# A change to a kernel

A Trainium2 kernel in raw Bass. Each change is traced through the code before it is run; then its result is given, and at the end why.

## The inputs

From the reference program:

~~~python
kernel_name = 'mk_vit_tower_d1_tok_img768_r4_3ce28e'
~~~

The reference program's inputs, by name, type and shape:

~~~text
x: float32 [64, 3, 64, 64]
L0_tok_gamma: float32 [3840]
L0_tok_beta: float32 [3840]
L0_tok_W: float32 [3840, 192]
L0_tok_b: float32 [192]
L0_attn_W_qkv: float32 [192, 576]
L0_attn_b_qkv: float32 [576]
L0_attn_W_proj: float32 [192, 192]
L0_attn_b_proj: float32 [192]
L0_attn_W_gp: float32 [192, 49]
L0_attn_alpha: float32 []
L0_ffn_v_w: float32 [192]
L0_ffn_v_b: float32 []
L0_ffn_gate_w: float32 [192, 8]
L0_ffn_gate_b: float32 [8]
L0_ffn_w1: float32 [8, 192, 768]
L0_ffn_b1: float32 [8, 768]
L0_ffn_w2: float32 [8, 768, 192]
L0_ffn_b2: float32 [8, 192]
L0_ffn_out_w: float32 [2, 192]
L0_ffn_out_b: float32 [192]
L0_ffn_bk_scale: float32 [192]
~~~

## The kernel

This version passes the check below. Parts that the changes do not touch are left out, as marked.

~~~python
from contextlib import ExitStack
import concourse.bass as bass
from concourse import mybir
F32 = mybir.dt.float32
F32R = mybir.dt.float32r
BF16 = mybir.dt.bfloat16
I32 = mybir.dt.int32
U32 = mybir.dt.uint32
ACT = mybir.ActivationFunctionType
ALU = mybir.AluOpType
AX = mybir.AxisListType
P = 128
IMAGES, PLACES, D = 64, 16, 192
TOKENS = IMAGES * PLACES
TILES = TOKENS // P
HALF = TILES // 2
RING = 4
SPLIT = 2
HT = HALF * P
LO = 128
HI = D - LO
SHIFTS = 5
FEATURES = 3840
CHUNKS = 8
INNER = 6
EDGE = 96
CROWS = [P] * INNER + [EDGE] * 2
GROUPS = 49
VG = D + GROUPS
E, F = 8, 768
FC = F // P
FH = F // 2
TOP = 2
BLOCKS = (TOP * TOKENS - E) // P + E
BCOLS = BLOCKS + 1
FAR = 2 * TOP * TOKENS
RAW = 2
BR = 96
EPS = 1e-5
SCALE = float(D) ** -0.5
C_ID, C_DIAG, C_TRI, C_ONE = 0, 128, 256, 384
C_MULT = 512
C_EXP = C_MULT + CHUNKS
C_THR = C_EXP + E
C_RESET = C_THR + E
C_BLK = C_RESET + E * TILES
C_BLK128 = C_BLK + BCOLS
C_TILE = C_BLK128 + BCOLS
C_PART = C_TILE + TOP * TILES
C_OFF = C_PART + 1
C_ALL = C_OFF + P
def tower(nc, pixels, mult_w, edge_w, gammas_betas, tok_b, wqkv, wpg, b_proj, alpha, gate, w1, bias1, w2, b2, spec_w, bk,
          consts, out):
    hn2_rows = nc.dram_tensor("hn2_rows", (TOKENS, D), F32, kind="Internal").ap()
    y_rows = nc.dram_tensor("y_rows", (TOP * TOKENS, D), F32, kind="Internal").ap()
    with ExitStack() as ctx:
        def sb(name, shape, dt=F32):
            return ctx.enter_context(nc.sbuf_tensor(name, shape, dt))
        def sem(name):
            return ctx.enter_context(nc.semaphore(name))
        bank = [ctx.enter_context(nc.psum_tensor(f"bank{i}", [P, 512], F32)) for i in range(5, 8)]
        psT = ctx.enter_context(nc.psum_tensor("psT", [P, 4, 512], F32))
        psE = ctx.enter_context(nc.psum_tensor("psE", [P, 512], F32))
        b0, b1, b2k, b3 = (psT[:, i, :] for i in range(4))
        b4 = psE[:, :]
        b5, b6, b7 = (t[:, :] for t in bank)
        cst = sb("cst", [P, C_ALL])
        sizes = [2 * TOKENS, TOKENS, 2 * D, CHUNKS * (D + 1), SHIFTS * D, SHIFTS * D, TILES * D, D]
        with nc.sbuf_tensor("X", [P, CHUNKS, TOKENS], F32) as X, nc.sbuf_tensor("early", [P, sum(sizes)], F32) as early:
# ... lines 70 to 72 left out
        raw = shared[:, 0:RAW * F].rearrange("p (a f) -> p a f", a=RAW)
        w1bh = sb("w1bh", [P, E, F], F32R)
        w1ah = sb("w1ah", [P, E, F], F32R)
# ... lines 76 to 80 left out
        part = [early[:, starts[i]:starts[i + 1]] for i in range(len(sizes))]
# ... lines 82 to 122 left out
        hT = qk[:, 1, 0:F].rearrange("p (c n) -> p c n", n=P)
# ... lines 124 to 138 left out
        vT = sb("vT", [TILES, P])
        lg = sb("lg", [P, TILES, E])
        gate_st = sb("gate_st", [P, 3, TILES])
        pr = sb("pr", [P, TILES, E])
        m8 = sb("m8", [P, TILES, 8])
        i8 = sb("i8", [P, TILES, 8], U32)
        cw = sb("cw", [P, TOP, TILES])
        idxf = sb("idxf", [P, TOP, TILES])
        oh = sb("oh", [P, TOP, TILES, E])
        ohp = sb("ohp", [P, TOP, TILES, E])
        M = sb("M", [P, TILES, E])
# ... lines 150 to 154 left out
        slots = sb("slots", [P, 3, TOP * TILES])
        sloti = sb("sloti", [P, 2, TOP * TILES], I32)
        gidr = sb("gidr", [P, BCOLS], I32)
        offb = sb("offb", [P, P], BF16)
        offs = sb("offs", [P, TOP * TILES], BF16)
        JH, JB = TOP * TILES * P // 2, TOP * TILES * BCOLS
        ohoff = shared[:, 0:JH].bitcast(BF16).rearrange("p (r n) -> p r n", n=P)
        ohblk = shared[:, JH:JH + JB].rearrange("p (r n) -> p r n", n=BCOLS)
        tabr = shared[:, JH + JB:JH + 2 * JB].bitcast(BF16).rearrange("p (r a n) -> p r a n", a=2, n=BCOLS)
        tab = sb("tab", [P, 5, BCOLS])
        gid = sb("gid", [P, BCOLS], I32)
        sid = sb("sid", [P, BCOLS], I32)
        cur = sb("cur", [P, 2], I32)
# ... lines 168 to 170 left out
        nblk = sb("nblk", [1, 2], I32)
# ... lines 172 to 179 left out
        add = sb("add", [P, PLACES, 2])
        ch = sb("ch", [P, PLACES, 2])
        chj = sb("chj", [P, PLACES, 2])
        chd = sb("chd", [P, 2, PLACES])
        back = sb("back", [IMAGES, PLACES, 2])
        z = sb("z", [IMAGES, 2, PLACES])
        zz = sb("zz", [IMAGES, 4, PLACES])
        xg = sb("xg", [P, D])
        xah = sb("xah", [P, P], F32R)
        xal = sb("xal", [P, P], F32R)
        xbb = sb("xbb", [P, P], F32R)
        xbh = sb("xbh", [P, P], F32R)
        ysb = sb("ysb", [P, D])
# ... lines 193 to 196 left out
        ident = cst[:, C_ID:C_ID + P]
        diag = cst[:, C_DIAG:C_DIAG + P]
        ones = cst[:, C_ONE:C_ONE + P]
        half = [slice(0, HALF), slice(HALF, TILES)]
        cols = [slice(0, HT), slice(HT, TOKENS)]
        names = """s_cst s_gb s_tokb s_qkv s_wp s_bpr s_alpha s_gate s_b2 s_sw d_b1 d_bias s_w2 s_bk
            v_weff a_sq v_chain p_chain p_prod p_acc pe_w t_sum t_bias v_bias v_h p_hb pe_hT a_hT pe_qk av_qk a_q v_qk pe_vg a_vp a_gelu
            v_gsub a_gexp v_gw pe_gwT a_gwT pe_wvT a_wvT pe_wg a_wg
            pe_s pe_gw v_csub a_cexp v_A pe_AT a_AT pe_o v_h1 d_hn2 pe_h2T v_hT pe_gate v_v pe_vT a_vT d_v
            v_lsub a_lexp v_M pe_rank v_tabr pe_tab v_tab v_emap p_ones a_sig v_sig v_comb pe_combT v_feat d_feat v_sw
            a_combT d_gather pe_xT a_xh pe_up0 pe_up1 a_ge pe_hgT v_hgT pe_y v_y d_scatter pe_base v_base
            d_yb0 d_yb1 d_yb2 d_yb3 v_out d_out p_gidx p_sidx p_pass p_col v_sq p_done p_hi p_lo p_b1 v_xl v_cmul a_Aw a_hn v_nmr v_offs p_off v_hnb a_off v_var a_sd""".split()
        S = {n: sem(n) for n in dict.fromkeys(names)}
        d_x = [sem(f"d_x{c}") for c in range(CHUNKS)]
        d_raw = [sem(f"d_raw{i}") for i in range(RAW)]
# ... lines 212 to 214 left out
        def _(sp):
            sp.dma_start(cst[:, :], consts).then_inc(S["s_cst"], 16)
            sp.dma_start(gb[:, :, :, :], gammas_betas).then_inc(S["s_gb"], 16)
            for c in range(CHUNKS):
# ... lines 219 to 255 left out
            def second_weights(e):
                sp.dma_start(w2s[:, e * FC:(e + 1) * FC, :],
                             w2[e].rearrange("(c p) d -> p c d", p=P)).then_inc(S["s_w2"], 16)
# ... lines 259 to 285 left out
        def _(pool):
# ... lines 287 to 318 left out
            pool.tensor_tensor(colsum, weff[:, 0, 0:D], weff[:, 1, 0:D], ALU.add).then_inc(S["p_col"], 1)
# ... lines 320 to 322 left out
                pool.tensor_tensor(colsum[0:k], colsum[0:k], weff[0:k, c, 0:D], ALU.add).then_inc(S["p_col"], 1)
# ... lines 324 to 331 left out
            pool.tensor_copy(b1h[:, :], b1r[:, :]).then_inc(S["p_b1"], 1)
            pool.wait_ge(S["p_b1"], 1)
            pool.tensor_tensor(b1l[:, :], b1r[:, :], b1h[:, :].bitcast(F32), ALU.subtract).then_inc(S["p_b1"], 1)
# ... lines 335 to 339 left out
            for c in range(2 * E):
                e = c % E
                if c > 0:
                    pool.wait_ge(S["p_lo"], c)
                pool.wait_ge(d_raw[c % RAW], 32 * (c // RAW + 1))
                hi = (w1ah if c < E else w1bh)[:, e, :]
                pool.tensor_copy(hi, raw[:, c % RAW, :]).then_inc(S["p_hi"], 1)
                pool.wait_ge(S["p_hi"], c + 1)
                k = P if c < E else HI
                pool.tensor_tensor((w1al if c < E else w1bl)[0:k, e, :], raw[0:k, c % RAW, :],
                                   hi[0:k].bitcast(F32), ALU.subtract).then_inc(S["p_lo"], 1)
            pool.wait_ge(S["pe_o"], 2)
            pool.wait_ge(S["p_lo"], 2 * E)
            pool.memset(feat[:, :], 1.0).then_inc(S["p_ones"], 1)
            pool.wait_ge(S["v_tab"], 1)
            pool.wait_ge(S["v_emap"], 1)
            pool.wait_ge(S["d_hn2"], 32)
            m = pool.value_load(nblk[0:1, 1:2], min_val=TOP * TOKENS // P - 2, max_val=BLOCKS - 2)
            last_row = pool.to_reg(TOP * TOKENS - 1)
            def gather(b):
                pool.tensor_copy(cur[:, 0:1], gid[:, bass.ds(b, 1)]).then_inc(S["p_gidx"], 1)
                pool.wait_ge(S["p_gidx"], b + 1)
                pool.sem_inc(S["p_pass"], 1)
                pool.indirect_dma_start(xg[:, :], None, hn2_rows,
                                        bass.IndirectOffsetOnAxis(cur[:, 0:1], 0)
                                        ).then_inc(S["d_gather"], 16)
            def scatter(b):
                pool.wait_ge(S["v_y"], b + 1)
                pool.sem_inc(S["p_pass"], 1)
                pool.tensor_copy(cur[:, 1:2], sid[:, bass.ds(b, 1)]).then_inc(S["p_sidx"], 1)
                pool.wait_ge(S["p_sidx"], b + 1)
                pool.sem_inc(S["p_pass"], 1)
                pool.indirect_dma_start(y_rows, bass.IndirectOffsetOnAxis(cur[:, 1:2], 0), ysb[:, :], None,
                                        bounds_check=last_row, oob_is_err=False
                                        ).then_inc(S["d_scatter"], 16)
            gather(0)
            for b in range(1, 3):
                pool.wait_ge(S["pe_xT"], b)
                gather(b)
            with pool.Fori(0, m) as i:
                pool.wait_ge(S["pe_xT"], i + 3)
                pool.sem_inc(S["p_pass"], 1)
                gather(i + 3)
                scatter(i)
            scatter(m)
            scatter(m + 1)
            pool.wait_ge(S["d_scatter"], m * 16 + 32)
            pool.sem_inc(S["p_done"], 1)
        @block.scalar
        def _(act):
# ... lines 390 to 395 left out
            act.wait_ge(S["v_var"], 1)
            act.activation(st[:, 6, :], st[:, 5, :], ACT.Sqrt).then_inc(S["a_sd"], 1)
            def deviation(f, turn):
                act.wait_ge(S["v_var"], turn)
                act.activation(sd[:, half[f]], var[:, half[f]], ACT.Sqrt).then_inc(S["a_sd"], 1)
            def norm_rows(src, f):
                for t in range(f * HALF + SPLIT, (f + 1) * HALF):
                    act.activation(hn[:, t, :], src[:, t, :], ACT.Identity, bias=nmr[:, t:t + 1],
                                   scale=rstd[:, t:t + 1]).then_inc(S["a_hn"], 1)
            act.wait_ge(S["pe_wvT"], 1)
            act.activation(wvTa[:, :], b7[:, 0:D + 1], ACT.Copy).then_inc(S["a_wvT"], 1)
            act.activation(wvTb[:, :], b7[0:HI, 256:256 + D + 1], ACT.Copy).then_inc(S["a_wvT"], 1)
            act.wait_ge(S["pe_wg"], 1)
            act.activation(wga[:, :], b7[:, 0:VG], ACT.Copy).then_inc(S["a_wg"], 1)
            act.activation(wgb[:, :], b7[0:HI + 1, 256:256 + VG], ACT.Copy).then_inc(S["a_wg"], 1)
            for f in range(2):
                deviation(f, f + 2)
                act.wait_ge(S["v_nmr"], f + 1)
                norm_rows(h, f)
            for f in range(2):
                act.wait_ge(S["pe_hT"], f + 1)
                act.activation(hnTa[:, cols[f]], (b7, b4)[f], ACT.Copy).then_inc(S["a_hT"], 1)
            for f in range(2):
                act.wait_ge(S["pe_qk"], 3 * f + 1)
                act.activation(q0[:, cols[f]], b0, ACT.Copy).then_inc(S["a_q"], 1)
                act.wait_ge(S["pe_qk"], 3 * f + 2)
                act.activation(k0[:, cols[f]], b1, ACT.Copy).then_inc(S["a_q"], 1)
                act.wait_ge(S["pe_vg"], f + 1)
                act.activation(gw[:, half[f], :].rearrange("p (a b) g -> p a b g", b=2), vg[:, :, :, D:VG],
                               ACT.Gelu).then_inc(S["a_gelu"], 1)
                act.activation(vp[:, half[f], :].rearrange("p (a b) g -> p a b g", b=2), vg[:, :, :, 0:D],
                               ACT.Copy).then_inc(S["a_vp"], 1)
            act.wait_ge(S["s_alpha"], 16)
            act.activation(sig[:, 1:2], sig[:, 0:1], ACT.Exp, scale=-1.0).then_inc(S["a_sig"], 1)
            for f in range(2):
                act.wait_ge(S["v_gsub"], f + 1)
                act.activation(gw[:, half[f], :], gw[:, half[f], :], ACT.Exp).then_inc(S["a_gexp"], 1)
            for f in range(2):
                act.wait_ge(S["pe_gwT"], f + 1)
                act.activation(gwT[:, cols[f]], (b0, b1)[f][0:GROUPS, :], ACT.Copy).then_inc(S["a_gwT"], 1)
            for f in range(2):
                act.wait_ge(S["v_csub"], f + 1)
                act.activation(ct[:, half[f], :], ct[:, half[f], :], ACT.Exp).then_inc(S["a_cexp"], 1)
            for f in range(2):
                act.wait_ge(S["pe_AT"], f + 1)
                act.activation(AT[:, half[f], :].rearrange("p t n -> p (t n)"), (b0, b1)[f],
                               ACT.Copy).then_inc(S["a_AT"], 1)
            for f in range(2):
                deviation(f, f + 4)
                act.wait_ge(S["v_nmr"], f + 3)
                norm_rows(hb, f)
            for f in range(2):
                act.wait_ge(S["pe_h2T"], f + 1)
                act.activation(hnTa[:, cols[f]], (b7, b4)[f], ACT.Copy).then_inc(S["a_hT"], 1)
            act.wait_ge(S["v_lsub"], 1)
            act.activation(pr[:, :, :], lg[:, :, :], ACT.Exp).then_inc(S["a_lexp"], 1)
            act.wait_ge(S["pe_vT"], 1)
            act.activation(vT[:, :], b4[0:TILES, 0:P], ACT.Copy).then_inc(S["a_vT"], 1)
            for f in range(2):
                act.wait_ge(S["pe_combT"], f + 1)
                act.activation(combT[:, cols[f]], (b5, b6)[f][0:E, :], ACT.Copy).then_inc(S["a_combT"], 1)
            act.wait_ge(S["v_emap"], 1)
            n = act.value_load(nblk[0:1, 0:1], min_val=TOP * TOKENS // P, max_val=BLOCKS)
            def high_x(b):
                act.activation(xah[:, :], b7[:, 0:P], ACT.Copy).then_inc(S["a_xh"], 1)
                act.activation(xbb[0:HI, :], b7[0:HI, P:2 * P], ACT.Copy).then_inc(S["a_xh"], 1)
                act.wait_ge(S["a_xh"], b * 3 + 2)
                act.activation(xbh[0:HI, :], xbb[0:HI, :].bitcast(F32), ACT.Copy).then_inc(S["a_xh"], 1)
            def gelu(part):
                act.activation(hg[:, part * FH:(part + 1) * FH], (b0, b1)[part][:, 0:FH],
                               ACT.Gelu_apprx_tanh).then_inc(S["a_ge"], 1)
# ... lines 467 to 484 left out
        def _(dve):
            count = [0]
            def link(ins):
                count[0] += 1
                ins.then_inc(S["v_chain"], 1)
                dve.wait_ge(S["v_chain"], count[0])
# ... lines 491 to 494 left out
            def sum_squares(c):
                k = CROWS[c]
                dve.wait_ge(S["a_sq"], c + 1)
                mult = cst[0:k, C_MULT + c:C_MULT + c + 1]
                if c == 0:
                    ins = dve.tensor_scalar(sqsum[:, :], Xsq[:, 0, :], mult, None, ALU.mult)
                else:
                    dve.wait_ge(S["v_sq"], c)
                    ins = dve.scalar_tensor_tensor(sqsum[0:k], Xsq[0:k, c % 2, :], mult, sqsum[0:k], ALU.mult, ALU.add)
                ins.then_inc(S["v_sq"], 1)
# ... lines 505 to 531 left out
            dve.tensor_scalar(st[:, 5, :], st[:, 2, :], EPS, None, ALU.add).then_inc(S["v_var"], 1)
# ... lines 533 to 555 left out
                dve.tensor_scalar(var[:, half[f]], mv[:, half[f], 1], EPS, None, ALU.add).then_inc(S["v_var"], 1)
# ... lines 557 to 560 left out
                dve.sem_inc(S["v_nmr"], 1)
# ... lines 562 to 631 left out
            gv = psT[:, 2:4, 0:HALF * 16].rearrange("p f (t n) -> p f t n", n=16)
            by = lambda a: a.rearrange("p (f t) -> p f t", f=2)
            dve.tensor_scalar(by(vcl[:, :]), gv[:, :, :, E], -3.0, 3.0, ALU.max, ALU.min).then_inc(S["v_v"], 1)
            link(dve.tensor_reduce(by(gate_st[:, 0, :]), gv[:, :, :, 0:E], AX.X, ALU.max))
            dve.tensor_tensor(lg[:, :, :].rearrange("p (f t) e -> p f t e", f=2), gv[:, :, :, 0:E],
                              by(gate_st[:, 0, :]).unsqueeze(3).broadcast_to([P, 2, HALF, E]),
                              ALU.subtract).then_inc(S["v_lsub"], 1)
            dve.wait_ge(S["a_lexp"], 1)
            link(dve.tensor_reduce(gate_st[:, 1, :], pr[:, :, :], AX.X, ALU.add))
            link(dve.reciprocal(gate_st[:, 2, :], gate_st[:, 1, :]))
            link(dve.tensor_tensor(pr[:, :, :], pr[:, :, :],
                                   gate_st[:, 2, :].unsqueeze(2).broadcast_to([P, TILES, E]), ALU.mult))
            for t in range(TILES):
                ins = dve.max(m8[:, t, :], pr[:, t, :])
            link(ins)
            for t in range(TILES):
                ins = dve.max_index(i8[:, t, :], m8[:, t, :], pr[:, t, :])
            link(ins)
            link(dve.tensor_copy(idxf[:, :, :], i8[:, :, 0:TOP].rearrange("p t j -> p j t")))
            link(dve.tensor_tensor(oh[:, :, :, :].rearrange("p j t e -> p (j t) e"),
                                   idxf[:, :, :].rearrange("p j t -> p (j t)").unsqueeze(2).broadcast_to(
                                       [P, TOP * TILES, E]),
                                   cst[:, C_EXP:C_EXP + E].unsqueeze(1).broadcast_to([P, TOP * TILES, E]),
                                   ALU.is_equal))
            dve.tensor_tensor(M[:, :, :], oh[:, 0], oh[:, 1], ALU.add).then_inc(S["v_M"], 1)
            link(dve.tensor_tensor(gate_st[:, 0, :], m8[:, :, 0], m8[:, :, 1], ALU.add))
            link(dve.reciprocal(gate_st[:, 1, :], gate_st[:, 0, :]))
            link(dve.tensor_tensor(cw[:, :, :], m8[:, :, 0:TOP].rearrange("p t j -> p j t"),
                                   gate_st[:, 1, :].unsqueeze(1).broadcast_to([P, TOP, TILES]), ALU.mult))
            dve.wait_ge(S["pe_rank"], 1)
            tot = b3[:, 0:E * TILES]
            pre = b3[:, 256:256 + E * TILES]
            fl = lambda a: a.rearrange("p e t -> p (e t)")
            link(dve.tensor_tensor_scan(fl(incl[:, :, :]), cst[:, C_RESET:C_RESET + E * TILES], tot, 0.0,
                                        ALU.mult, ALU.add))
# ... lines 667 to 679 left out
            link(dve.tensor_copy(sloti[:, 0, :], slots[:, 0, :]))
            link(dve.tensor_scalar(sloti[:, 1, :], sloti[:, 0, :], P - 1, None, ALU.bitwise_and))
            link(dve.tensor_copy(slots[:, 1, :], sloti[:, 1, :]))
            dve.tensor_copy(offs[:, :], slots[:, 1, :])
            link(dve.tensor_tensor(slots[:, 2, :], slots[:, 0, :], slots[:, 1, :], ALU.subtract))
            dve.wait_ge(S["p_lo"], 2 * E)
            JT = TOP * TILES
            dve.tensor_tensor(ohoff[:, :, :], offs[:, :].unsqueeze(2).broadcast_to([P, JT, P]),
                              offb[:, :].unsqueeze(1).broadcast_to([P, JT, P]), ALU.is_equal)
            link(dve.tensor_tensor(ohblk[:, :, :], slots[:, 2, :].unsqueeze(2).broadcast_to([P, JT, BCOLS]),
                                   cst[:, C_BLK128:C_BLK128 + BCOLS].unsqueeze(1).broadcast_to([P, JT, BCOLS]),
                                   ALU.is_equal))
            dve.tensor_scalar(tabr[:, :, 0, :], ohblk[:, :, :], cst[:, C_PART:C_PART + 1], None, ALU.mult)
            dve.tensor_tensor(tabr[:, :, 1, :], ohblk[:, :, :],
                              cst[:, C_TILE:C_TILE + JT].unsqueeze(2).broadcast_to([P, JT, BCOLS]),
                              ALU.mult).then_inc(S["v_tabr"], 1)
# ... lines 696 to 705 left out
            dve.scalar_tensor_tensor(sid[:, :], tab[:, 2, :], -1.0, tab[:, 3, :], ALU.add, ALU.add)
            link(dve.tensor_scalar(gidr[:, :], tab[:, 2, :], -1.0, 0.0, ALU.add, ALU.max))
            dve.tensor_scalar(gid[:, :], gidr[:, :], TOKENS - 1, None, ALU.bitwise_and).then_inc(S["v_tab"], 1)
            for j in range(TOP):
                ins = dve.tensor_tensor(combt[:, j], oh[:, j], cw[:, j, :].unsqueeze(2).broadcast_to([P, TILES, E]),
                                        ALU.mult)
            link(ins)
# ... lines 713 to 719 left out
            dve.tensor_scalar(a4[:, :, 1, 0], v4[:, :, 1], -1.0, None, ALU.mult)
            link(dve.memset(add[:, :, 1], -1.0))
            link(dve.tensor_copy(ch[:, 0, :], add[:, 0, :]))
            for n in range(1, PLACES):
                link(dve.tensor_tensor_reduce(chj[:, n, :], ch[:, n - 1, :], ch[:, n - 1, :], 1.0, 0.0, ALU.mult,
                                              ALU.add, chd[:, 0, n:n + 1]))
                link(dve.reciprocal(chd[:, 1, n:n + 1], chd[:, 0, n:n + 1]))
                link(dve.scalar_tensor_tensor(ch[:, n, :], ch[:, n - 1, :], chd[:, 1, n:n + 1], add[:, n, :],
                                              ALU.mult, ALU.add))
            c4 = ch[:, :, :].rearrange("p (a b) c -> p a b c", b=2)
            link(dve.tensor_scalar(c4[:, :, 1, 0], c4[:, :, 1, 0], -1.0, None, ALU.mult))
            link(dve.tensor_copy(back[:, :, :], ch[IMAGES:P, ::-1, :]))
# ... lines 732 to 739 left out
            link(dve.scalar_tensor_tensor(z[:, 1, :], zz[:, 1, :], -1.0, zz[:, 3, :], ALU.mult, ALU.mult))
            link(dve.tensor_scalar(z[:, :, :], z[:, :, :], -10.0, 10.0, ALU.max, ALU.min))
            dve.sem_inc(S["v_feat"], 1)
            m = dve.value_load(nblk[0:1, 1:2], min_val=TOP * TOKENS // P - 2, max_val=BLOCKS - 2)
            def low_x(b):
                dve.wait_ge(S["a_xh"], b * 3 + 2)
                dve.tensor_tensor(xal[:, :], b7[:, 0:P], xah[:, :].bitcast(F32), ALU.subtract)
                dve.tensor_tensor(xbb[HI:P, :], b7[0:HI, P:2 * P], xbb[0:HI, :].bitcast(F32),
                                  ALU.subtract).then_inc(S["v_xl"], 1)
            def take_h(b):
                for part in range(2):
                    dve.wait_ge(S["pe_hgT"], b * 2 + part + 1)
                    dve.tensor_copy(hT[:, 3 * part:3 * part + 3, :].rearrange("p c n -> p (c n)"),
                                    (b2k, b3)[part][:, 0:FH]).then_inc(S["v_hgT"], 1)
            def take_y(b):
                dve.wait_ge(S["pe_y"], b + 1)
                dve.tensor_copy(ysb[:, :], b4[:, 0:D]).then_inc(S["v_y"], 1)
            low_x(0)
            low_x(1)
            take_h(0)
            low_x(2)
            take_y(0)
            with dve.Fori(0, m) as i:
                take_h(i + 1)
                low_x(i + 3)
                dve.wait_ge(S["d_scatter"], i * 16 + 16)
                take_y(i + 1)
            take_h(m + 1)
            dve.wait_ge(S["d_scatter"], m * 16 + 16)
            take_y(m + 1)
            for t in range(TILES):
# ... lines 771 to 785 left out
        def _(pe):
            tview = psT[:, :, :].rearrange("p a (b n) -> p a b n", b=2)
            def tok(t):
                return slice(t * P, (t + 1) * P)
# ... lines 790 to 806 left out
            V = 2 * D
# ... lines 808 to 830 left out
            for f in range(2):
# ... lines 832 to 845 left out
                for t in range(HALF):
                    dst = vg[:, t // 2, t % 2, 0:VG]
                    T = f * HALF + t
# ... lines 849 to 851 left out
            for f in range(2):
                pe.wait_ge(S["a_q"], 2 * f + 2)
                pe.wait_ge(S["v_qk"], f + 1)
                for t in range(HALF):
                    T = f * HALF + t
# ... lines 857 to 866 left out
            for f in range(2):
                pe.wait_ge(S["a_gwT"], f + 1)
                for t in range(HALF):
                    T = f * HALF + t
                    mm = pe.matmul((b6, b5)[f][:, tok(t)], gwT[:, tok(T)], gwT[:, tok(T)], start=True, stop=True)
                mm.then_inc(S["pe_gw"], 1)
            for f in range(2):
# ... lines 874 to 879 left out
                for t in range(HALF):
                    T = f * HALF + t
# ... lines 882 to 885 left out
            for f in range(2):
                pe.wait_ge(S["v_hnb"], f + 3)
                pe.wait_ge(S["a_hn"], (f + 3) * (HALF - SPLIT))
                for t in range(HALF):
                    pe.transpose((b7, b4)[f][:, tok(t)], hn[:, f * HALF + t, 0:LO], ident)
                for t in range(HALF):
                    mm = pe.transpose((b0, b1)[f][0:HI, tok(t)], hn[:, f * HALF + t, LO:D], ident)
                mm.then_inc(S["pe_h2T"], 1)
                pe.wait_ge(S["a_hT"], f + 3)
                pe.wait_ge(S["v_hT"], f + 3)
                for t in range(HALF):
                    T = f * HALF + t
# ... lines 898 to 902 left out
            pe.wait_ge(S["v_v"], 1)
            pe.transpose(b4[0:TILES, 0:P], vcl[:, :], ident).then_inc(S["pe_vT"], 1)
            pe.wait_ge(S["v_M"], 1)
            mo = M[:, :, :].rearrange("p t e -> p e t")
            pe.matmul(b3[:, 0:E * TILES], ones, mo, start=True, stop=True)
            pe.matmul(b3[:, 256:256 + E * TILES], cst[:, C_TRI:C_TRI + P], mo, start=True,
                      stop=True).then_inc(S["pe_rank"], 1)
            pe.wait_ge(S["v_tabr"], 1)
            JT = TOP * TILES
            for r in range(JT):
                mm = pe.matmul(b2k[:, 0:2 * BCOLS], ohoff[:, r, :], tabr[:, r, :, :].rearrange("p a b -> p (a b)"),
                               start=(r == 0), stop=(r == JT - 1))
# ... lines 915 to 925 left out
            def expert(b):
                return pe.value_load(emap[0:1, bass.ds(b, 1)], min_val=0, max_val=E - 1)
            first = expert(0)
            last_expert = pe.alloc_register("last_expert")
            pe.reg_mov(last_expert, first)
            def turn_x():
                pe.transpose(b7[:, 0:P], xg[:, 0:LO], ident)
                pe.transpose(b7[0:HI, P:2 * P], xg[:, LO:D], ident).then_inc(S["pe_xT"], 1)
            def up(part, e, b):
                dst = (b0, b1)[part][:, 0:FH]
                fs = slice(part * FH, (part + 1) * FH)
                pe.matmul(dst, xah[:, :], w1ah[:, bass.ds(e, 1), fs], start=True, stop=False)
                pe.matmul(dst, xah[:, :], w1al[:, bass.ds(e, 1), fs], start=False, stop=False)
                pe.matmul(dst, xbh[0:HI + 2, :], w1bl[:, bass.ds(e, 1), fs], start=False, stop=False)
                if part == 0:
                    pe.wait_ge(S["v_xl"], b + 1)
                pe.matmul(dst, xal[:, :], w1ah[:, bass.ds(e, 1), fs], start=False, stop=False)
                pe.matmul(dst, xbb[:, :], w1bh[:, bass.ds(e, 1), fs], start=False,
                          stop=True).then_inc(S[f"pe_up{part}"], 1)
            def turn_h():
                for c in range(FC):
                    part = c // 3
                    mm = pe.transpose((b2k, b3)[part][:, (c % 3) * P:(c % 3 + 1) * P], hg[:, c * P:(c + 1) * P],
                                      ident)
                    if c % 3 == 2:
                        mm.then_inc(S["pe_hgT"], 1)
            def down(e):
                for c in range(FC):
                    mm = pe.matmul(b4[:, 0:D], hT[:, c, :], w2s[:, bass.ds(e * FC + c, 1), :], start=(c == 0),
                                   stop=(c == FC - 1))
                mm.then_inc(S["pe_y"], 1)
            pe.wait_ge(S["d_gather"], 16)
            pe.wait_ge(S["a_vT"], 1)
            turn_x()
            pe.wait_ge(S["a_xh"], 3)
            up(0, first, 0)
            up(1, first, 0)
            pe.wait_ge(S["d_gather"], 32)
            turn_x()
            with pe.Fori(1, n) as i:
                e_down = pe.snap(last_expert, min_val=0, max_val=E - 1)
                e_up = expert(i)
                pe.reg_mov(last_expert, e_up)
                pe.wait_ge(S["a_xh"], i * 3 + 3)
                up(0, e_up, i)
                pe.wait_ge(S["a_ge"], i * 2)
                pe.wait_ge(S["v_tab"], 1)
                turn_h()
                up(1, e_up, i)
                pe.wait_ge(S["d_gather"], i * 16 + 32)
                turn_x()
                pe.wait_ge(S["v_hgT"], i * 2)
                down(e_down)
            pe.wait_ge(S["a_ge"], n * 2)
            turn_h()
            pe.wait_ge(S["v_hgT"], n * 2)
            down(pe.snap(last_expert, min_val=0, max_val=E - 1))
            pe.wait_ge(S["a_combT"], 2)
# ... lines 984 to 1002 left out
    mult = np.broadcast_to((1 + side[:, None] + side[None, :])[:, :, None], (16, 16, 3)).reshape(INNER, P)
# ... lines 1004 to 1021 left out
    rows = lambda z: z.reshape(64, 3, 4, 16, 4).transpose(3, 1, 0, 2, 4).reshape(48, TOKENS)
# ... lines 1023 to 1043 left out
def kernel(**inputs):
# ... lines 1045 to 1050 left out
    def vec(v):
        a, b = lay_rows(v)
        full = _np.zeros((CHUNKS, P, SHIFTS), v.dtype)
        full[:INNER] = a[..., 0]
        full[INNER:, :EDGE, 0] = b[..., 0]
        return full.transpose(1, 0, 2)
# ... lines 1057 to 1071 left out
    for name, a in laid.items():
        a = _np.ascontiguousarray(a)
        arrays[f"in_{name}_dram"] = a
        args.append(nc.dram_tensor(f"in_{name}_dram", a.shape, _mybir.dt.from_np(a.dtype), kind="ExternalInput").ap())
    args.append(nc.dram_tensor("out_0_dram", (TOKENS, D), _mybir.dt.float32, kind="ExternalOutput").ap())
# ... lines 1077 to 1080 left out
~~~

## The check

Each version is built for the chip and then run in the instruction-level simulator with its race detector on. The run must end, and the outputs must be finite and agree with the reference within bounds. A version can fail by a data race, a semaphore race, a deadlock, NaN or inf, wrong values, a read of memory that it has not written, or a refusal by the build. The simulator fills memory that was never written with NaN and refuses most reads of bytes that still belong to an earlier tile. The race detector takes semaphore waits and drains, with what follows from them, as order. Queue order serves between TensorE's matmuls and transposes, except in the row-tile case below; on another engine it does not order a compute instruction's write after an earlier compute instruction's read, whatever the distance. It also counts as data races, when nothing orders them, two engines on one PSUM bank and 32-partition quadrant, reads included; two matmuls from different row tiles of one tiling mode into one bank and quadrant; and two Pool instructions in which different Q7 cores both read or both write the same 16 partitions, the cores being counted from each operand's start partition. A wait on an engine's compute instruction covers its earlier compute instructions. Most reads of SBUF or PSUM bytes last written under another tensor's name are refused, padding included.

## Change 1, to the kernel above

~~~diff
--- before.py
+++ after.py
@@ -142,6 +142,7 @@
         pr = sb("pr", [P, TILES, E])
         m8 = sb("m8", [P, TILES, 8])
         i8 = sb("i8", [P, TILES, 8], U32)
+        best = sb("best", [P, TOP, TILES])
         cw = sb("cw", [P, TOP, TILES])
         idxf = sb("idxf", [P, TOP, TILES])
         oh = sb("oh", [P, TOP, TILES, E])
@@ -156,7 +157,6 @@
         sloti = sb("sloti", [P, 2, TOP * TILES], I32)
         gidr = sb("gidr", [P, BCOLS], I32)
         offb = sb("offb", [P, P], BF16)
-        offs = sb("offs", [P, TOP * TILES], BF16)
         JH, JB = TOP * TILES * P // 2, TOP * TILES * BCOLS
         ohoff = shared[:, 0:JH].bitcast(BF16).rearrange("p (r n) -> p r n", n=P)
         ohblk = shared[:, JH:JH + JB].rearrange("p (r n) -> p r n", n=BCOLS)
@@ -184,6 +184,7 @@
         back = sb("back", [IMAGES, PLACES, 2])
         z = sb("z", [IMAGES, 2, PLACES])
         zz = sb("zz", [IMAGES, 4, PLACES])
+        xg_first = sb("xg_first", [P, D])
         xg = sb("xg", [P, D])
         xah = sb("xah", [P, P], F32R)
         xal = sb("xal", [P, P], F32R)
@@ -205,7 +206,7 @@
             pe_s pe_gw v_csub a_cexp v_A pe_AT a_AT pe_o v_h1 d_hn2 pe_h2T v_hT pe_gate v_v pe_vT a_vT d_v
             v_lsub a_lexp v_M pe_rank v_tabr pe_tab v_tab v_emap p_ones a_sig v_sig v_comb pe_combT v_feat d_feat v_sw
             a_combT d_gather pe_xT a_xh pe_up0 pe_up1 a_ge pe_hgT v_hgT pe_y v_y d_scatter pe_base v_base
-            d_yb0 d_yb1 d_yb2 d_yb3 v_out d_out p_gidx p_sidx p_pass p_col v_sq p_done p_hi p_lo p_b1 v_xl v_cmul a_Aw a_hn v_nmr v_offs p_off v_hnb a_off v_var a_sd""".split()
+            d_yb0 d_yb1 d_yb2 d_yb3 v_out d_out p_gidx p_sidx p_pass p_col v_sq p_done p_hi p_lo p_b1 v_xl a_hi v_blk a_tabr a_top v_top v_cmul a_Aw a_hn v_nmr v_offs p_off v_hnb a_off v_var a_sd""".split()
         S = {n: sem(n) for n in dict.fromkeys(names)}
         d_x = [sem(f"d_x{c}") for c in range(CHUNKS)]
         d_raw = [sem(f"d_raw{i}") for i in range(RAW)]
@@ -343,8 +344,11 @@
                     pool.wait_ge(S["p_lo"], c)
                 pool.wait_ge(d_raw[c % RAW], 32 * (c // RAW + 1))
                 hi = (w1ah if c < E else w1bh)[:, e, :]
-                pool.tensor_copy(hi, raw[:, c % RAW, :]).then_inc(S["p_hi"], 1)
-                pool.wait_ge(S["p_hi"], c + 1)
+                if c % 2 == 0:
+                    pool.tensor_copy(hi, raw[:, c % RAW, :]).then_inc(S["p_hi"], 1)
+                    pool.wait_ge(S["p_hi"], c // 2 + 1)
+                else:
+                    pool.wait_ge(S["a_hi"], c // 2 + 1)
                 k = P if c < E else HI
                 pool.tensor_tensor((w1al if c < E else w1bl)[0:k, e, :], raw[0:k, c % RAW, :],
                                    hi[0:k].bitcast(F32), ALU.subtract).then_inc(S["p_lo"], 1)
@@ -356,11 +360,11 @@
             pool.wait_ge(S["d_hn2"], 32)
             m = pool.value_load(nblk[0:1, 1:2], min_val=TOP * TOKENS // P - 2, max_val=BLOCKS - 2)
             last_row = pool.to_reg(TOP * TOKENS - 1)
-            def gather(b):
+            def gather(b, rows):
                 pool.tensor_copy(cur[:, 0:1], gid[:, bass.ds(b, 1)]).then_inc(S["p_gidx"], 1)
                 pool.wait_ge(S["p_gidx"], b + 1)
                 pool.sem_inc(S["p_pass"], 1)
-                pool.indirect_dma_start(xg[:, :], None, hn2_rows,
+                pool.indirect_dma_start(rows[:, :], None, hn2_rows,
                                         bass.IndirectOffsetOnAxis(cur[:, 0:1], 0)
                                         ).then_inc(S["d_gather"], 16)
             def scatter(b):
@@ -372,14 +376,14 @@
                 pool.indirect_dma_start(y_rows, bass.IndirectOffsetOnAxis(cur[:, 1:2], 0), ysb[:, :], None,
                                         bounds_check=last_row, oob_is_err=False
                                         ).then_inc(S["d_scatter"], 16)
-            gather(0)
-            for b in range(1, 3):
-                pool.wait_ge(S["pe_xT"], b)
-                gather(b)
+            gather(0, xg_first)
+            gather(1, xg)
+            pool.wait_ge(S["pe_xT"], 2)
+            gather(2, xg)
             with pool.Fori(0, m) as i:
                 pool.wait_ge(S["pe_xT"], i + 3)
                 pool.sem_inc(S["p_pass"], 1)
-                gather(i + 3)
+                gather(i + 3, xg)
                 scatter(i)
             scatter(m)
             scatter(m + 1)
@@ -402,6 +406,10 @@
                 for t in range(f * HALF + SPLIT, (f + 1) * HALF):
                     act.activation(hn[:, t, :], src[:, t, :], ACT.Identity, bias=nmr[:, t:t + 1],
                                    scale=rstd[:, t:t + 1]).then_inc(S["a_hn"], 1)
+            def high_w1(c):
+                act.wait_ge(d_raw[c % RAW], 32 * (c // RAW + 1))
+                act.activation((w1ah if c < E else w1bh)[:, c % E, :], raw[:, c % RAW, :],
+                               ACT.Copy).then_inc(S["a_hi"], 1)
             act.wait_ge(S["pe_wvT"], 1)
             act.activation(wvTa[:, :], b7[:, 0:D + 1], ACT.Copy).then_inc(S["a_wvT"], 1)
             act.activation(wvTb[:, :], b7[0:HI, 256:256 + D + 1], ACT.Copy).then_inc(S["a_wvT"], 1)
@@ -415,11 +423,15 @@
             for f in range(2):
                 act.wait_ge(S["pe_hT"], f + 1)
                 act.activation(hnTa[:, cols[f]], (b7, b4)[f], ACT.Copy).then_inc(S["a_hT"], 1)
+            act.wait_ge(S["v_h"], 2)
+            act.wait_ge(S["t_bias"], 1)
+            high_w1(1)
             for f in range(2):
                 act.wait_ge(S["pe_qk"], 3 * f + 1)
                 act.activation(q0[:, cols[f]], b0, ACT.Copy).then_inc(S["a_q"], 1)
                 act.wait_ge(S["pe_qk"], 3 * f + 2)
                 act.activation(k0[:, cols[f]], b1, ACT.Copy).then_inc(S["a_q"], 1)
+                high_w1(2 * f + 3)
                 act.wait_ge(S["pe_vg"], f + 1)
                 act.activation(gw[:, half[f], :].rearrange("p (a b) g -> p a b g", b=2), vg[:, :, :, D:VG],
                                ACT.Gelu).then_inc(S["a_gelu"], 1)
@@ -430,27 +442,40 @@
             for f in range(2):
                 act.wait_ge(S["v_gsub"], f + 1)
                 act.activation(gw[:, half[f], :], gw[:, half[f], :], ACT.Exp).then_inc(S["a_gexp"], 1)
+            high_w1(7)
             for f in range(2):
                 act.wait_ge(S["pe_gwT"], f + 1)
                 act.activation(gwT[:, cols[f]], (b0, b1)[f][0:GROUPS, :], ACT.Copy).then_inc(S["a_gwT"], 1)
             for f in range(2):
                 act.wait_ge(S["v_csub"], f + 1)
                 act.activation(ct[:, half[f], :], ct[:, half[f], :], ACT.Exp).then_inc(S["a_cexp"], 1)
+                if f == 0:
+                    high_w1(9)
             for f in range(2):
                 act.wait_ge(S["pe_AT"], f + 1)
                 act.activation(AT[:, half[f], :].rearrange("p t n -> p (t n)"), (b0, b1)[f],
                                ACT.Copy).then_inc(S["a_AT"], 1)
+                if f == 0:
+                    high_w1(11)
             for f in range(2):
                 deviation(f, f + 4)
                 act.wait_ge(S["v_nmr"], f + 3)
                 norm_rows(hb, f)
+                if f == 0:
+                    high_w1(13)
             for f in range(2):
                 act.wait_ge(S["pe_h2T"], f + 1)
                 act.activation(hnTa[:, cols[f]], (b7, b4)[f], ACT.Copy).then_inc(S["a_hT"], 1)
+            high_w1(15)
+            act.wait_ge(S["pe_vT"], 1)
+            act.activation(vT[:, :], b4[0:TILES, 0:P], ACT.Copy).then_inc(S["a_vT"], 1)
             act.wait_ge(S["v_lsub"], 1)
             act.activation(pr[:, :, :], lg[:, :, :], ACT.Exp).then_inc(S["a_lexp"], 1)
-            act.wait_ge(S["pe_vT"], 1)
-            act.activation(vT[:, :], b4[0:TILES, 0:P], ACT.Copy).then_inc(S["a_vT"], 1)
+            act.wait_ge(S["v_top"], 1)
+            act.activation(best[:, :, :], best[:, :, :], ACT.Exp).then_inc(S["a_top"], 1)
+            act.wait_ge(S["v_blk"], 1)
+            act.activation(tabr[:, :, 0, :], ohblk[:, :, :], ACT.Copy,
+                           scale=cst[:, C_PART:C_PART + 1]).then_inc(S["a_tabr"], 1)
             for f in range(2):
                 act.wait_ge(S["pe_combT"], f + 1)
                 act.activation(combT[:, cols[f]], (b5, b6)[f][0:E, :], ACT.Copy).then_inc(S["a_combT"], 1)
@@ -632,20 +657,11 @@
             gv = psT[:, 2:4, 0:HALF * 16].rearrange("p f (t n) -> p f t n", n=16)
             by = lambda a: a.rearrange("p (f t) -> p f t", f=2)
             dve.tensor_scalar(by(vcl[:, :]), gv[:, :, :, E], -3.0, 3.0, ALU.max, ALU.min).then_inc(S["v_v"], 1)
-            link(dve.tensor_reduce(by(gate_st[:, 0, :]), gv[:, :, :, 0:E], AX.X, ALU.max))
-            dve.tensor_tensor(lg[:, :, :].rearrange("p (f t) e -> p f t e", f=2), gv[:, :, :, 0:E],
-                              by(gate_st[:, 0, :]).unsqueeze(3).broadcast_to([P, 2, HALF, E]),
-                              ALU.subtract).then_inc(S["v_lsub"], 1)
-            dve.wait_ge(S["a_lexp"], 1)
-            link(dve.tensor_reduce(gate_st[:, 1, :], pr[:, :, :], AX.X, ALU.add))
-            link(dve.reciprocal(gate_st[:, 2, :], gate_st[:, 1, :]))
-            link(dve.tensor_tensor(pr[:, :, :], pr[:, :, :],
-                                   gate_st[:, 2, :].unsqueeze(2).broadcast_to([P, TILES, E]), ALU.mult))
             for t in range(TILES):
-                ins = dve.max(m8[:, t, :], pr[:, t, :])
+                ins = dve.max(m8[:, t, :], gv[:, t // HALF, t % HALF, 0:E])
             link(ins)
             for t in range(TILES):
-                ins = dve.max_index(i8[:, t, :], m8[:, t, :], pr[:, t, :])
+                ins = dve.max_index(i8[:, t, :], m8[:, t, :], gv[:, t // HALF, t % HALF, 0:E])
             link(ins)
             link(dve.tensor_copy(idxf[:, :, :], i8[:, :, 0:TOP].rearrange("p t j -> p j t")))
             link(dve.tensor_tensor(oh[:, :, :, :].rearrange("p j t e -> p (j t) e"),
@@ -654,10 +670,12 @@
                                    cst[:, C_EXP:C_EXP + E].unsqueeze(1).broadcast_to([P, TOP * TILES, E]),
                                    ALU.is_equal))
             dve.tensor_tensor(M[:, :, :], oh[:, 0], oh[:, 1], ALU.add).then_inc(S["v_M"], 1)
-            link(dve.tensor_tensor(gate_st[:, 0, :], m8[:, :, 0], m8[:, :, 1], ALU.add))
-            link(dve.reciprocal(gate_st[:, 1, :], gate_st[:, 0, :]))
-            link(dve.tensor_tensor(cw[:, :, :], m8[:, :, 0:TOP].rearrange("p t j -> p j t"),
-                                   gate_st[:, 1, :].unsqueeze(1).broadcast_to([P, TOP, TILES]), ALU.mult))
+            dve.tensor_tensor(lg[:, :, :].rearrange("p (f t) e -> p f t e", f=2), gv[:, :, :, 0:E],
+                              by(m8[:, :, 0]).unsqueeze(3).broadcast_to([P, 2, HALF, E]),
+                              ALU.subtract).then_inc(S["v_lsub"], 1)
+            dve.tensor_tensor(best[:, :, :], m8[:, :, 0:TOP].rearrange("p t j -> p j t"),
+                              m8[:, :, 0].unsqueeze(1).broadcast_to([P, TOP, TILES]),
+                              ALU.subtract).then_inc(S["v_top"], 1)
             dve.wait_ge(S["pe_rank"], 1)
             tot = b3[:, 0:E * TILES]
             pre = b3[:, 256:256 + E * TILES]
@@ -680,16 +698,15 @@
             link(dve.tensor_copy(sloti[:, 0, :], slots[:, 0, :]))
             link(dve.tensor_scalar(sloti[:, 1, :], sloti[:, 0, :], P - 1, None, ALU.bitwise_and))
             link(dve.tensor_copy(slots[:, 1, :], sloti[:, 1, :]))
-            dve.tensor_copy(offs[:, :], slots[:, 1, :])
             link(dve.tensor_tensor(slots[:, 2, :], slots[:, 0, :], slots[:, 1, :], ALU.subtract))
             dve.wait_ge(S["p_lo"], 2 * E)
             JT = TOP * TILES
-            dve.tensor_tensor(ohoff[:, :, :], offs[:, :].unsqueeze(2).broadcast_to([P, JT, P]),
-                              offb[:, :].unsqueeze(1).broadcast_to([P, JT, P]), ALU.is_equal)
             link(dve.tensor_tensor(ohblk[:, :, :], slots[:, 2, :].unsqueeze(2).broadcast_to([P, JT, BCOLS]),
                                    cst[:, C_BLK128:C_BLK128 + BCOLS].unsqueeze(1).broadcast_to([P, JT, BCOLS]),
                                    ALU.is_equal))
-            dve.tensor_scalar(tabr[:, :, 0, :], ohblk[:, :, :], cst[:, C_PART:C_PART + 1], None, ALU.mult)
+            dve.sem_inc(S["v_blk"], 1)
+            for r in range(JT):
+                dve.tensor_scalar(ohoff[:, r, :], offb[:, :], slots[:, 1, r:r + 1], None, ALU.is_equal)
             dve.tensor_tensor(tabr[:, :, 1, :], ohblk[:, :, :],
                               cst[:, C_TILE:C_TILE + JT].unsqueeze(2).broadcast_to([P, JT, BCOLS]),
                               ALU.mult).then_inc(S["v_tabr"], 1)
@@ -706,6 +723,16 @@
             dve.scalar_tensor_tensor(sid[:, :], tab[:, 2, :], -1.0, tab[:, 3, :], ALU.add, ALU.add)
             link(dve.tensor_scalar(gidr[:, :], tab[:, 2, :], -1.0, 0.0, ALU.add, ALU.max))
             dve.tensor_scalar(gid[:, :], gidr[:, :], TOKENS - 1, None, ALU.bitwise_and).then_inc(S["v_tab"], 1)
+            dve.wait_ge(S["a_lexp"], 1)
+            dve.wait_ge(S["a_top"], 1)
+            link(dve.tensor_reduce(gate_st[:, 1, :], pr[:, :, :], AX.X, ALU.add))
+            link(dve.reciprocal(gate_st[:, 2, :], gate_st[:, 1, :]))
+            link(dve.tensor_tensor(best[:, :, :], best[:, :, :],
+                                   gate_st[:, 2, :].unsqueeze(1).broadcast_to([P, TOP, TILES]), ALU.mult))
+            link(dve.tensor_tensor(gate_st[:, 0, :], best[:, 0, :], best[:, 1, :], ALU.add))
+            link(dve.reciprocal(gate_st[:, 1, :], gate_st[:, 0, :]))
+            link(dve.tensor_tensor(cw[:, :, :], best[:, :, :],
+                                   gate_st[:, 1, :].unsqueeze(1).broadcast_to([P, TOP, TILES]), ALU.mult))
             for j in range(TOP):
                 ins = dve.tensor_tensor(combt[:, j], oh[:, j], cw[:, j, :].unsqueeze(2).broadcast_to([P, TILES, E]),
                                         ALU.mult)
@@ -720,12 +747,45 @@
             dve.tensor_scalar(a4[:, :, 1, 0], v4[:, :, 1], -1.0, None, ALU.mult)
             link(dve.memset(add[:, :, 1], -1.0))
             link(dve.tensor_copy(ch[:, 0, :], add[:, 0, :]))
-            for n in range(1, PLACES):
-                link(dve.tensor_tensor_reduce(chj[:, n, :], ch[:, n - 1, :], ch[:, n - 1, :], 1.0, 0.0, ALU.mult,
-                                              ALU.add, chd[:, 0, n:n + 1]))
-                link(dve.reciprocal(chd[:, 1, n:n + 1], chd[:, 0, n:n + 1]))
-                link(dve.scalar_tensor_tensor(ch[:, n, :], ch[:, n - 1, :], chd[:, 1, n:n + 1], add[:, n, :],
-                                              ALU.mult, ALU.add))
+            def fraction(start, stop):
+                for n in range(start, stop):
+                    link(dve.tensor_tensor_reduce(chj[:, n, :], ch[:, n - 1, :], ch[:, n - 1, :], 1.0, 0.0, ALU.mult,
+                                                  ALU.add, chd[:, 0, n:n + 1]))
+                    link(dve.reciprocal(chd[:, 1, n:n + 1], chd[:, 0, n:n + 1]))
+                    link(dve.scalar_tensor_tensor(ch[:, n, :], ch[:, n - 1, :], chd[:, 1, n:n + 1], add[:, n, :],
+                                                  ALU.mult, ALU.add))
+            m = dve.value_load(nblk[0:1, 1:2], min_val=TOP * TOKENS // P - 2, max_val=BLOCKS - 2)
+            def low_x(b):
+                dve.wait_ge(S["a_xh"], b * 3 + 2)
+                dve.tensor_tensor(xal[:, :], b7[:, 0:P], xah[:, :].bitcast(F32), ALU.subtract)
+                dve.tensor_tensor(xbb[HI:P, :], b7[0:HI, P:2 * P], xbb[0:HI, :].bitcast(F32),
+                                  ALU.subtract).then_inc(S["v_xl"], 1)
+            def take_h(b):
+                for part in range(2):
+                    dve.wait_ge(S["pe_hgT"], b * 2 + part + 1)
+                    dve.tensor_copy(hT[:, 3 * part:3 * part + 3, :].rearrange("p c n -> p (c n)"),
+                                    (b2k, b3)[part][:, 0:FH]).then_inc(S["v_hgT"], 1)
+            def take_y(b):
+                dve.wait_ge(S["pe_y"], b + 1)
+                dve.tensor_copy(ysb[:, :], b4[:, 0:D]).then_inc(S["v_y"], 1)
+            fraction(1, 4)
+            low_x(0)
+            fraction(4, 7)
+            low_x(1)
+            fraction(7, 9)
+            take_h(0)
+            low_x(2)
+            take_y(0)
+            fraction(9, 12)
+            take_h(1)
+            low_x(3)
+            dve.wait_ge(S["d_scatter"], 16)
+            take_y(1)
+            fraction(12, PLACES)
+            take_h(2)
+            low_x(4)
+            dve.wait_ge(S["d_scatter"], 32)
+            take_y(2)
             c4 = ch[:, :, :].rearrange("p (a b) c -> p a b c", b=2)
             link(dve.tensor_scalar(c4[:, :, 1, 0], c4[:, :, 1, 0], -1.0, None, ALU.mult))
             link(dve.tensor_copy(back[:, :, :], ch[IMAGES:P, ::-1, :]))
@@ -740,26 +800,7 @@
             link(dve.scalar_tensor_tensor(z[:, 1, :], zz[:, 1, :], -1.0, zz[:, 3, :], ALU.mult, ALU.mult))
             link(dve.tensor_scalar(z[:, :, :], z[:, :, :], -10.0, 10.0, ALU.max, ALU.min))
             dve.sem_inc(S["v_feat"], 1)
-            m = dve.value_load(nblk[0:1, 1:2], min_val=TOP * TOKENS // P - 2, max_val=BLOCKS - 2)
-            def low_x(b):
-                dve.wait_ge(S["a_xh"], b * 3 + 2)
-                dve.tensor_tensor(xal[:, :], b7[:, 0:P], xah[:, :].bitcast(F32), ALU.subtract)
-                dve.tensor_tensor(xbb[HI:P, :], b7[0:HI, P:2 * P], xbb[0:HI, :].bitcast(F32),
-                                  ALU.subtract).then_inc(S["v_xl"], 1)
-            def take_h(b):
-                for part in range(2):
-                    dve.wait_ge(S["pe_hgT"], b * 2 + part + 1)
-                    dve.tensor_copy(hT[:, 3 * part:3 * part + 3, :].rearrange("p c n -> p (c n)"),
-                                    (b2k, b3)[part][:, 0:FH]).then_inc(S["v_hgT"], 1)
-            def take_y(b):
-                dve.wait_ge(S["pe_y"], b + 1)
-                dve.tensor_copy(ysb[:, :], b4[:, 0:D]).then_inc(S["v_y"], 1)
-            low_x(0)
-            low_x(1)
-            take_h(0)
-            low_x(2)
-            take_y(0)
-            with dve.Fori(0, m) as i:
+            with dve.Fori(2, m) as i:
                 take_h(i + 1)
                 low_x(i + 3)
                 dve.wait_ge(S["d_scatter"], i * 16 + 16)
@@ -891,6 +932,7 @@
                 for t in range(HALF):
                     mm = pe.transpose((b0, b1)[f][0:HI, tok(t)], hn[:, f * HALF + t, LO:D], ident)
                 mm.then_inc(S["pe_h2T"], 1)
+            for f in range(2):
                 pe.wait_ge(S["a_hT"], f + 3)
                 pe.wait_ge(S["v_hT"], f + 3)
                 for t in range(HALF):
@@ -908,6 +950,7 @@
             pe.matmul(b3[:, 256:256 + E * TILES], cst[:, C_TRI:C_TRI + P], mo, start=True,
                       stop=True).then_inc(S["pe_rank"], 1)
             pe.wait_ge(S["v_tabr"], 1)
+            pe.wait_ge(S["a_tabr"], 1)
             JT = TOP * TILES
             for r in range(JT):
                 mm = pe.matmul(b2k[:, 0:2 * BCOLS], ohoff[:, r, :], tabr[:, r, :, :].rearrange("p a b -> p (a b)"),
@@ -928,9 +971,9 @@
             first = expert(0)
             last_expert = pe.alloc_register("last_expert")
             pe.reg_mov(last_expert, first)
-            def turn_x():
-                pe.transpose(b7[:, 0:P], xg[:, 0:LO], ident)
-                pe.transpose(b7[0:HI, P:2 * P], xg[:, LO:D], ident).then_inc(S["pe_xT"], 1)
+            def turn_x(rows):
+                pe.transpose(b7[:, 0:P], rows[:, 0:LO], ident)
+                pe.transpose(b7[0:HI, P:2 * P], rows[:, LO:D], ident).then_inc(S["pe_xT"], 1)
             def up(part, e, b):
                 dst = (b0, b1)[part][:, 0:FH]
                 fs = slice(part * FH, (part + 1) * FH)
@@ -956,12 +999,12 @@
                 mm.then_inc(S["pe_y"], 1)
             pe.wait_ge(S["d_gather"], 16)
             pe.wait_ge(S["a_vT"], 1)
-            turn_x()
+            turn_x(xg_first)
             pe.wait_ge(S["a_xh"], 3)
             up(0, first, 0)
             up(1, first, 0)
             pe.wait_ge(S["d_gather"], 32)
-            turn_x()
+            turn_x(xg)
             with pe.Fori(1, n) as i:
                 e_down = pe.snap(last_expert, min_val=0, max_val=E - 1)
                 e_up = expert(i)
@@ -973,7 +1016,7 @@
                 turn_h()
                 up(1, e_up, i)
                 pe.wait_ge(S["d_gather"], i * 16 + 32)
-                turn_x()
+                turn_x(xg)
                 pe.wait_ge(S["v_hgT"], i * 2)
                 down(e_down)
             pe.wait_ge(S["a_ge"], n * 2)
~~~

### Trace

1. The hunks, in order.
 - A new SBUF tensor `best` [P, 2, TILES]; `offs` is dropped; `xg_first` [P, 192] is added.
 - Semaphores `a_hi v_blk a_tabr a_top v_top` are added.
 - Pool high part: even `c` stays on Pool (`p_hi`), odd `c` moves to ACT (`a_hi`).
 - `gather` takes `rows`; gathers 0 and 1 are issued without a `pe_xT` wait between them.
 - ACT: `high_w1` calls for 1, 3, ..., 15; the `vT` copy moves before `a_lexp`; there is an Exp of `best`; `tabr[:, :, 0, :]` is now written by ACT.
 - DVE: `max`/`max_index` read `gv` in PSUM; the subtraction into `lg` moves behind `v_M`; softmax weights are computed after `v_tab`; `ohoff` is built per `r`.
 - DVE: `fraction` is interleaved with expert blocks 0 to 2; the `Fori` starts at 2.
 - PE: the `pe_h2T` loop is split; a wait on `a_tabr` is added; `turn_x(rows)`.

2. Split counts of `hi`. For c=0, `p_hi` reaches 1 and the wait is 0//2+1 = 1. For c=1, the `a_hi` wait is 1. For c=2, `p_hi` 2. For c=15, the `a_hi` wait is 8, and ACT calls `high_w1` for 1,3,5,7,9,11,13,15, which is eight times. Pool's subtraction follows the matching increment, so `p_lo` reaches 16 only after every `hi`.

3. Can `high_w1` read `raw` too early? It waits `d_raw[1] >= 32 * (c // 2 + 1)`: 32 for c=1, 64 for c=3, 256 for c=15, the same values Pool waits for. Buffer reuse depends on the SP loads, whose lines are left out. Pool's `p_lo` for an odd `c` covers ACT's read through `a_hi`, so a load that waits on `p_lo` is safe. Whether SP holds a load behind something ACT produces later cannot be seen.

4. Legality of `dve.max_index(i8[:, t, :], m8[:, t, :], gv[...])`. `gv` is one PSUM input and `m8` is in SBUF. Even two PSUM inputs would fall under the exception that the Trainium skill's PSUM page makes for the match-value pairs. Softmax is monotonic, so the indices of the top two logits are those of the probabilities.

5. Banks of `gv`. `gv = psT[:, 2:4, 0:HALF * 16]`; HALF is 4, so this is columns 0 to 63 of `psT[:, 2, :]` and of `psT[:, 3, :]`, which are `b2k` and `b3`. The last reader matters now. Before the change both `gv` reads (the reduction and the subtraction) preceded `v_M` on DVE, with `dve.wait_ge(S["a_lexp"], 1)` following `v_lsub` and covering them.

6. After the change DVE issues:
 `dve.tensor_tensor(M[:, :, :], oh[:, 0], oh[:, 1], ALU.add).then_inc(S["v_M"], 1)`
 and then
 `dve.tensor_tensor(lg..., gv[:, :, :, 0:E], by(m8[:, :, 0])..., ALU.subtract).then_inc(S["v_lsub"], 1)`.
 PE runs `pe.wait_ge(S["v_M"], 1)` and then `pe.matmul(b3[:, 0:E * TILES], ones, mo, start=True, stop=True)`, writing columns 0 to 63 of `b3`, and a second matmul to `b3[:, 256:320]`.

7. Is there a wait that keeps the matmul behind the subtraction? PE's preceding lines are `pe.wait_ge(S["v_v"], 1)`, the `vcl` transpose into `b4`, then `v_M`. `v_v` is incremented earlier still. Nothing on PE waits for `v_lsub` or `v_top`; only ACT waits for those. `v_M` = 1 says that `M` is written, and covers DVE instructions up to it, not the one after it. So for f=1 (tiles 4 to 7) DVE reads `psT[:, 3, 0:64]` while PE may write exactly those columns, all 128 partitions. The two are unordered on every schedule.

8. It is the same bytes and also the same bank and quadrants. The Trainium skill's PSUM page says that a TensorE write against a VectorE read on one bank and 32-partition quadrant at once is a collision, so even disjoint columns would not help. This is a data race. If PE wins, `lg` holds totals in place of logits for half of the tiles, but the race comes first.

9. The `best` subtraction reads only `m8` in SBUF and is fine; `a_top` and `a_lexp` are both waited before DVE rewrites `best` and reads `pr`.

10. Gathers. `gather(0, xg_first)` issues the DMA with offsets `cur[:, 0:1]`; `gather(1, xg)` then starts with `pool.tensor_copy(cur[:, 0:1], gid[...])`. Formerly `pe_xT >= 1`, which followed `d_gather >= 16`, stood between. Now the only waits are on `p_gidx`, which covers the copy and not the DMA. The rewrite of `cur` is unordered with the first DMA's read of its offsets: a second data race. Both DMAs also increment `d_gather` while in flight, so `pe.wait_ge(S["d_gather"], 16)` can be met by a mixture. The Trainium skill's DMA page states that hazard for two DMAs in flight on one semaphore. That would be a semaphore race, met later than step 7.

11. `tabr`. ACT writes plane 0 after `v_blk` and DVE writes plane 1: disjoint bytes. `link` on `ohblk` precedes `v_blk`. PE waits for both `v_tabr` and `a_tabr`. `ohoff` reads `slots[:, 1, r:r + 1]`, linked earlier, and `v_tabr` covers the eight-tile loop's 16 writes.

12. DVE blocks. The prologue does low_x 0 to 4, take_h 0 to 2, take_y 0 to 2, with `d_scatter` waits of 16 and 32. The loop at i=2 does take_h(3), low_x(5), a wait of 48, take_y(3). The last trip, i=m-1, does low_x(m+2), as before. m is at least 14, so the start at 2 loses nothing.

13. Split `pe_h2T` loop. The transposes for f=1 use `b4` and `b1`, distinct from the `b7` and `b0` of f=0, so the ACT reads of f=0 meet no write there.

14. Weighing. The `b3` read moved behind `v_M` is certain to be unordered and is met first; the `cur` rewrite is also a data race, and the shared `d_gather` is a semaphore race later on. No deadlock follows from the printed lines. The forecast is a data race on PSUM bank `b3` between the DVE subtraction into `lg` and the PE rank matmul.

Verdict before the run: it fails with a data race (chance of passing: 3 in 100).

### Result

The version failed with a data race.

~~~text
PsumBankConflict: PSUM bank conflict (core 0): PE WRITE(psT) and the earlier DVE READ(psT) both use PSUM bank 6, partitions 0-31, and nothing orders them: the earlier instruction is DVE instruction #193 and engine PE is only synchronized with DVE instructions through #192.
Prior Instruction I-937 : DVE TensorTensor out=[dt.float32@lg_set:[[64, 128], [1, 64]]] in=[dt.float32@psT_set+1024:[[2048, 128], [512, 2], [16, 4], [1, 8]], dt.float32@m8_set:[[64, 128], [8, 8], [0, 8]]] op=AluOpType.subtract  update:S[v_lsub]++1
Current Instruction I-1566 :  PE Matmult wait:S[v_M]>=1 out=[dt.float32@psT_set+1536:[[2048, 128], [1, 64]]] in=[dt.float32@M_set:[[64, 128], [1, 8], [8, 8]], dt.float32@cst_set+384:[[793, 128], [1, 128]]] start_tensor_calc=True stop_tensor_calc=True tile_size=(128, 128) tile_position=(0, 0) 
~~~

## Trying a fix

Step 7: DVE #193, the `lg` subtraction, reads `psT` bank 6; PE's `v_M` wait covers only #192. PE must await `v_lsub`. Step 10's two hazards need `gather(0, xg_first)` complete before `gather(1, xg)`: a `d_gather` wait orders both the `cur` rewrite and the increments.

~~~diff
--- before.py
+++ after.py
@@ -378,4 +378,5 @@
                                         ).then_inc(S["d_scatter"], 16)
             gather(0, xg_first)
+            pool.wait_ge(S["d_gather"], 16)
             gather(1, xg)
             pool.wait_ge(S["pe_xT"], 2)
@@ -946,4 +947,5 @@
             pe.transpose(b4[0:TILES, 0:P], vcl[:, :], ident).then_inc(S["pe_vT"], 1)
             pe.wait_ge(S["v_M"], 1)
+            pe.wait_ge(S["v_lsub"], 1)
             mo = M[:, :, :].rearrange("p t e -> p e t")
             pe.matmul(b3[:, 0:E * TILES], ones, mo, start=True, stop=True)
~~~

The subtraction is the last `gv` read, so the `v_lsub` wait frees both banks; DVE needs no PE result before it, so no cycle arises. The `d_gather` wait lets gather 0 land before `cur` is rewritten, and gather 1 then increments after the counted 16, still without awaiting a transpose. The likely remaining risk is in left-out lines: the SP loads behind `high_w1`, shifted SBUF space, and where `nblk` is written before its earlier load. Chance of passing: 83 in 100.

The patched version passed the check.

The pass confirms that ordering PE behind the subtraction removes the reported conflict; the patched version was not run on a chip. It cures the fault, giving up the overlap of the rank matmuls with the subtraction and that of the first two gathers. The gather hunk was not tested alone. That step 10's hazards "need" gather 0 complete first is too strong: an offset column and a semaphore of its own for gather 0 would remove both and keep the two gathers in flight together. "DVE needs no PE result before it" is false: `gv` comes from PE's gate matmuls, issued before the new wait.

## Why change 1 failed

The rule that decides is in the check and the Trainium skill's PSUM page: two engines on one bank and 32-partition quadrant need an order. Before the change program order put the subtraction ahead of the `v_M` increment, so PE's wait covered it. By that page a TensorE write against a VectorE read raises `PSUM_COLLISION` and can return wrong data, so a chip could be harmed where the two overlap in time (not run).

The trace in hindsight. Steps 5 to 7 decided it. Step 5 counts two `gv` reads and misses a third, the clamp into `vcl`; it precedes `v_M` in both versions, so the finding stands.

Step 7 is false in "exactly those columns": the subtraction reads 8 of every 16, 32 of the 64 columns that the first rank matmul writes. The overlap and the finding stand.

The first result does not test step 10's faults, the rewrite of `cur` beside the first gather and two gathers counting on `d_gather`. The patched version orders both, but no run had these two faults with the PSUM fault cured, so it is not shown that the checker would have refused them.

Step 3 left the SP loads into `raw` open, since those lines are left out; the pass shows only that the checker accepted them.

To carry over. When a read of PSUM is moved behind the semaphore increment that releases TensorE, check which bank the released matmul writes and whether any wait on TensorE still covers the moved read.
